# A change to a kernel

A Trainium2 kernel in raw Bass. Each change is traced through the code before it is run; then its result is given, and at the end why.

## The inputs

The reference program's inputs, by name, type and shape:

~~~text
x: float32 [3125, 256]
src: int32 [50000]
dst: int32 [50000]
edge_type_16: int32 [50000]
edge_type_8: int32 [50000]
edge_weight: float32 [50000]
node_type_4: int32 [3125]
L0_gnn_task_embedding: float32 [256]
L0_gnn_edge_emb: float32 [16, 256]
L0_gnn_msg_W: float32 [256, 256]
L0_gnn_msg_b: float32 [256]
L0_gnn_att_W1: float32 [1024, 256]
L0_gnn_att_b1: float32 [256]
L0_gnn_att_W2: float32 [256, 1]
L0_gnn_att_b2: float32 [1]
L0_gnn_edge_scale: float32 []
L0_gnn_ma_W1: float32 [256, 512]
L0_gnn_ma_b1: float32 [512]
L0_gnn_ma_W2: float32 [512, 512]
L0_gnn_ma_b2: float32 [512]
L0_gnn_up_W1: float32 [512, 256]
L0_gnn_up_b1: float32 [256]
L0_gnn_up_W2: float32 [256, 256]
L0_gnn_up_b2: float32 [256]
L0_gnn_ua_W1: float32 [256, 512]
L0_gnn_ua_b1: float32 [512]
L0_gnn_ua_W2: float32 [512, 512]
L0_gnn_ua_b2: float32 [512]
L0_gnn_ln_g: float32 [256]
L0_gnn_ln_b: float32 [256]
L1_gnn_k_linears: float32 [4, 256, 256]
L1_gnn_q_linears: float32 [4, 256, 256]
L1_gnn_v_linears: float32 [4, 256, 256]
L1_gnn_a_linears: float32 [4, 256, 256]
L1_gnn_relation_att: float32 [8, 4, 64, 64]
L1_gnn_relation_msg: float32 [8, 4, 64, 64]
L1_gnn_relation_pri: float32 [8, 4]
L1_gnn_skip: float32 [4]
L2_gnn_W: float32 [8, 256, 64]
L2_gnn_a: float32 [8, 128]
L2_gnn_Wo: float32 [512, 256]
L2_gnn_bo: float32 [256]
L3_gnn_weight: float32 [8, 8192]
~~~

## The kernel

This version passes the check below. Parts that the changes do not touch are left out, as marked.

~~~python
from contextlib import ExitStack
import concourse.bass as bass
from concourse import mybir
F32 = mybir.dt.float32
I32 = mybir.dt.int32
BF16 = mybir.dt.bfloat16
U16 = mybir.dt.uint16
ALU = mybir.AluOpType
ACT = mybir.ActivationFunctionType
AX_X = mybir.AxisListType.X
P = 128
N = 3125
# ... lines 13 to 15 left out
D = 256
KD = D // P
E = 50000
ET = 16
NR = 8
# ... lines 21 to 27 left out
LANES = 8
HALVES = 2
TURN = LANES * HALVES
NCH = -(-(-(-(E + NT * (P - 1)) // P)) // TURN) * TURN
TL = 5
# ... lines 33 to 38 stand in the diff
CP = NCH // CG
BIG = 1e30
EPS = 1e-5
assert NT % TL == 0
class At:
    def __init__(self, i, phase, halves, lane, lanes):
        self.i, self.phase, self.half, self.lane = i, phase, phase % halves, lane
        self.item = i * (lanes * halves) + (phase * lanes + lane)
        self.back = phase // halves
    def turns(self, per, plus):
        return self.i * per + (self.back * per + plus)
class Steps:
    def __init__(self, b, name, lanes, halves=1, skewed=False, last_first=False):
        self.last_first = last_first
        if lanes == TL:
            before, b.node_steps = b.node_steps, self
            self.lane = before.lane if before else [b.sem(f"node_lane{j}") for j in range(lanes)]
# ... lines 56 to 59 left out
    def add(self, engine, run, after=None, apart=False, side=False, early=False):
        self.list.append((engine, self.n, run, after, apart, side, early))
        self.n += not side
        return self.n
    def reached(self, at, n):
        return at.i * (self.n * self.halves) + (self.base + self.n * at.phase + n + 1)
    def open_lanes(self, name, eng):
        if name == self.list[0][0]:
            for lane in self.lane:
                eng.sem_inc(lane, 1)
# ... lines 70 to 77 left out
    def queue(self, name, eng, i, phases=(0, 1, -1)):
# ... lines 79 to 82 left out
        for half in range(self.halves):
            for k in range(n_steps):
                for engine, n, run, after, apart, side, early in (reversed(self.list) if self.last_first else self.list):
                    for j, lane in enumerate(self.lane):
                        phase = half - (k < lag[j])
                        now = k - lag[j] + (n_steps if k < lag[j] else 0)
                        if engine != name or n != now + side or phase not in phases:
                            continue
# ... lines 91 to 94 left out
                        if apart:
                            eng.sem_inc(self.ticks, 1)
# ... lines 97 to 99 left out
class Build:
    def __init__(self, nc, ins, out, ctx):
# ... lines 102 to 112 stand in the diff
        self.iota = sb("iota", [P, P])
        self.iota_b = sb("iota_b", [P, P], BF16)
# ... lines 115 to 118 left out
        self.ps = self.ctx.enter_context(nc.psum_tensor("ps", [P, 8, BANK], F32))
    def sb(self, name, shape, dt=F32, ctx=None):
        return (ctx or self.ctx).enter_context(self.nc.sbuf_tensor(name, shape, dt))
    def sem(self, name):
        return self.ctx.enter_context(self.nc.semaphore(name))
# ... lines 124 to 130 left out
    def turned(self, lane, n=P):
        return self.ps[0:n, lane, 0:P // 2].bitcast(BF16)
# ... lines 133 to 148 left out
BLK = 16
# ... lines 150 to 152 left out
        sb = lambda n, s, d=F32: b.sb(n, s, d, ctx)
# ... lines 154 to 157 left out
        self.before, self.above = sb("before_p", [P, P], BF16), sb("above", [P, P])
        self.part_f, self.total = b.part_f, sb("total", [P, NT])
# ... lines 160 to 163 left out
        sb = lambda n, s, d=F32: b.sb(n, s, d, self.ctx)
        self.rows = sb("rows", [P, RC], I32)
        self.turn = sb("turn", [P, 2, BLK, 2, NT], BF16)
        flat, at = spare.rearrange("p a n -> p (a n)"), 2 * BLK * 2 * NT
# ... lines 168 to 178 left out
def lo_one_hots(e, b, r, blk):
    n, c0 = columns_of(blk), blk * BLK
    return e.tensor_tensor(r.lo_hot[:, blk % 2, 0:n, :], b.iota_b[:, :].unsqueeze(1).to_broadcast([P, n, P]),
                           r.lo_b[:, c0:c0 + n].unsqueeze(2).to_broadcast([P, n, P]), ALU.is_equal)
def sort_edges(b, r, load_more):
    nc, ins, ps = b.nc, b.ins, b.ps
# ... lines 185 to 187 left out
    with ExitStack() as own, nc.Block() as block:
        sb = lambda n, s, d=F32: b.sb(n, s, d, own)
# ... lines 190 to 205 left out
        def _(e):
# ... lines 207 to 214 left out
            for j, s in enumerate(b.stored):
                t0, t1 = j * TL, min(j * TL + NT // TL, NT - 1)
# ... lines 217 to 243 left out
        def _(e):
# ... lines 245 to 292 left out
            H = ps[:, 4, 0:BLK * NT].rearrange("d (j t) -> d t j", j=BLK)
# ... lines 294 to 341 left out
class Ranking:
    def __init__(self, b, r):
        self.b, self.r = b, r
        sem = lambda n: b.sem(f"rank_{n}")
# ... lines 346 to 353 left out
    def sync(self, e):
        r = self.r
        for blk in range(N_BLK):
            n, c0 = columns_of(blk), blk * BLK
# ... lines 358 to 395 left out
    def vector(self, e):
        b, r = self.b, self.r
        def choose(blk):
            n, c0, h = columns_of(blk), blk * BLK, blk % 2
# ... lines 400 to 427 left out
        for blk in range(N_BLK):
            n, c0, h = columns_of(blk), blk * BLK, blk % 2
# ... lines 430 to 482 left out
def node_pass(b, steps, before={}, after={}):
# ... lines 484 to 510 left out
    nc, ins, ps = b.nc, b.ins, b.ps
    steps = Steps(b, "film", 1)
    ld = b.sem("film_loaded")
    sb = lambda n, s, d=F32: b.sb(n, s, d, own)
# ... lines 515 to 554 left out
        for m, (out, add) in enumerate(((r0_t, msg_c), (ce_t, att_c))):
# ... lines 556 to 604 left out
def turn_tile(b, steps, xt, x_t, engine="scalar"):
    def turn(e, at):
        for k in range(KD):
            last = e.transpose(b.ps[:, at.lane, k * P:(k + 1) * P], xt(at)[:, k * P:(k + 1) * P], b.ident[:, :])
        return last
# ... lines 610 to 615 left out
class SlotRows:
    def __init__(self, b, own):
# ... lines 618 to 620 left out
        self.turned, self.kept, self.stored = (b.sem(f"slots_{n}") for n in ("turned", "kept", "stored"))
    def tensor(self, e):
# ... lines 623 to 628 left out
        last.then_inc(self.turned, 1)
    def vector(self, e):
        e.wait_ge(self.turned, 1)
        for bank, kept in ((5, self.kept_rows[0]), (6, self.kept_rows[1])):
            e.tensor_copy(kept[:, :, :], self.b.ps[0:CP, bank, :].rearrange("c (g q) -> c g q", g=CG)).then_inc(self.kept, 1)
    def sync(self, e):
        for n, (dram, kept) in enumerate(((self.dst, self.kept_rows[0]), (self.kind, self.kept_rows[1]))):
            e.wait_ge(self.kept, n + 1)
# ... lines 637 to 665 stand in the diff
    def sync(self, e):
        for g in range(NCH // GRP_T):
            if g >= 2:
                e.wait_ge(self.hot_t_made, 2 * (g - 1))
            for t, dram, parts in ((self.dst_row, self.slot_rows.dst, P), (self.type_row, self.slot_rows.kind, 3 * ET)):
                e.dma_start(t[:, g % 2, :, :].rearrange("p c q -> p (c q)"),
                            on_all(dram[g * GRP_T:(g + 1) * GRP_T, :].rearrange("c q -> (c q)"), parts)).then_inc(self.row_in[g % 2], 16)
    def scalar(self, e):
        b, w = self.b, self.w
        for t in range(self.PAIRS + 2):
            if t < self.PAIRS:
                e.wait_ge(self.joined, t + 1)
                e.activation(self.z[:, t % 3, :, :], self.z[:, t % 3, :, :], ACT.Gelu).then_inc(self.active, 1)
            if t < 2:
                continue
            g = (t - 2) // 2
            if t % 2 == 0:
                e.wait_ge(self.dotted, GRP_H * (g + 1))
                e.activation(self.bend[:, g % 3, :], self.dots[:, g % 3, :], ACT.Tanh, bias=w.att_b2[:, :]).then_inc(self.scaled, 1)
                e.wait_ge(self.scaled, 2 * g + 1)
# ... lines 686 to 695 stand in the diff
        return self.b.ps[:, 2 + g % 2, 0:GRP_H * P // 2].bitcast(BF16).rearrange("p (c q) -> p c q", c=GRP_H)
    def tensor(self, e):
        b, w = self.b, self.w
        regs, at = [e.alloc_register(f"edge0_t{j}") for j in range(8)], []
        def fetch(p):
            nonlocal at
            if p >= len(self.FETCH):
                e.wait_ge(self.joined, p - len(self.FETCH) + 1)
            for n in (2 * p, 2 * p + 1):
                if n % GRP_T == 0:
                    e.wait_ge(self.hot_t_made, 2 * (n // GRP_T + 1))
                    e.load(regs, b.tile_of[0:1, n:n + GRP_T])
                    at = [e.snap(r, min_val=0, max_val=NT - 1) for r in regs]
                half, k = n // GRP_T % 2, n % GRP_T
                out = b.ps[:, self.FETCH[p % 2], n % 2 * D:(n % 2 + 1) * D]
                row = b.tile(self.parts, at[k])
# ... lines 712 to 722 stand in the diff
                    e.wait_ge(self.weighted, GRP_H * (g - 1))
# ... lines 724 to 748 stand in the diff
                            ).then_inc(self.hot_t_made, 1)
        def add(n):
            nonlocal at
# ... lines 752 to 771 stand in the diff
                e.tensor_tensor(self.z[:, t % 3, :, :], b.ps[:, self.FETCH[t % 2], :].rearrange("p (c f) -> p c f", c=2),
                                self.rows[:, s:s + 2, 0:D], ALU.add).then_inc(self.joined, 1)
            if t % 2 and t < self.PAIRS:
                g = t // 2
                s = g * GRP_H % self.RING
                kind = b.met[:, g * GRP_H:(g + 1) * GRP_H, R_TYPE:R_TYPE + 1].bitcast(F32)
                e.tensor_tensor(self.rows[:, s:s + GRP_H, 2 * D:2 * D + ET], b.iota[:, 0:ET].unsqueeze(1).to_broadcast([P, GRP_H, ET]),
                                kind.to_broadcast([P, GRP_H, ET]), ALU.is_equal).then_inc(self.kinds, 1)
            if 1 <= t <= self.PAIRS:
                p = t - 1
                g = p // 2
                e.wait_ge(self.active, p + 1)
                if p % 2 == 0 and g >= 3:
                    e.wait_ge(self.scaled, 2 * (g - 3) + 1)
                for k in range(2):
                    z = self.z[:, p % 3, k, :]
# ... lines 788 to 796 stand in the diff
            block.sync(self.sync)
# ... lines 798 to 800 left out
def layer0(b):
    nc, ins = b.nc, b.ins
    with ExitStack() as ctx:
        sb = lambda n, s, d=F32, c=ctx: b.sb(n, s, d, c)
# ... lines 805 to 820 left out
        with ExitStack() as own:
            st, x_t = b.sb("stage0", [P, TL, 2 * D], F32, own), b.sb("x_t0", [P, TL, KD, P], F32, own)
            rows = SlotRows(b, own)
            steps, stored, was = Steps(b, "pre0", TL, skewed=True), b.stored, b.stores
            b.stores += 16 * (NT // TL)
            steps.add("scalar", lambda e, at: e.copy(st[:, at.lane, D:2 * D], b.tile(b.xs, at.item)), apart=True,
                      after=lambda e, at: e.wait_ge(stored[at.lane], at.turns(16, was)))
# ... lines 828 to 848 left out
            node_pass(b, steps, before={
# ... lines 850 to 852 left out
                after={"sync": lambda e: (rows.sync(e), b.wait_stores(e)), "tensor": rows.tensor, "vector": rows.vector})
# ... lines 854 to 857 left out
        with ExitStack() as own:
# ... lines 859 to 918 left out
            steps.add("vector", lambda e, at: e.tensor_tensor(Y(at), Y(at), xt[:, at.lane, :], ALU.add))
# ... lines 920 to 926 stand in the diff
class Segments:
    def __init__(self, b, ctx, slot_rows):
        sb = lambda n, s, d=F32: b.sb(n, s, d, ctx)
        self.seams, self.whole, self.through = (sb(n, [H2, NCH], BF16) for n in ("seams", "whole", "through"))
        self.opens = sb("opens", [H2, NW])
# ... lines 932 to 942 stand in the diff
    def tensor(self, e, b):
# ... lines 944 to 947 left out
        last.then_inc(self.turned, 1)
    def sem(self, name):
        if name not in self.sems:
            self.sems[name] = self.b.sem(f"attend_{name}")
        return self.sems[name]
    def open_tables(self, b, own):
        sb = lambda n, s, d=F32: b.sb(n, s, d, own)
# ... lines 955 to 957 left out
        self.first, self.last, self.local_f = (sb(f"seg_{k}", [H2, NCH]) for k in ("first", "last", "open"))
    def vector(self, e, b):
        kept, n = self.kept, [0]
        key, segs, same = self.key, self.segs, self.same
        def step(last, wait=True):
# ... lines 963 to 968 left out
        e.wait_ge(self.turned, 1)
# ... lines 970 to 988 left out
    def sync(self, e):
# ... lines 990 to 995 left out
        for h, dram in self.masks.items():
            rows = dram.rearrange("(g p h) f -> h p g f", g=CG, h=h)
            for k in range(h):
                e.dma_start(rows[k], flat).then_inc(self.stored, 16)
# ... lines 1000 to 1005 left out
class Attend:
    def __init__(self, b, seg, own, name, heads, acc, table, word, stride, parts, lent=0):
        sb = lambda n, s, d=F32: b.sb(f"{name}_{n}", s, d, own)
        sem = seg.sem
# ... lines 1010 to 1015 stand in the diff
        self.own_rows, self.lent_rows = sb("rows", [P, RING - lent, stride]), None
# ... lines 1017 to 1020 left out
        self.dst_row, self.hot_t = sb("dst_row", [P, 2, GRP_T, P], BF16), sb("hot_t", [P, 4, GRP_T, P], BF16)
        self.hot = sb("hot", [P, 2, GRP_H, P])
# ... lines 1023 to 1029 left out
        self.onto, self.lead, self.past, self.tail = (sb(n, [H, WIN]) for n in ("onto", "lead", "past", "tail"))
        self.last_in, self.first_last = sb("last_in", [H, WIN]), sb("first_last", [H, 2, WIN])
# ... lines 1032 to 1049 stand in the diff
    def slot(self, n):
        return n % RING
    def rows(self, s, n=1):
        own = RING - self.lent
        part, at = (self.own_rows[:, :, :], s) if s < own else (self.lent_rows, s - own)
        return part[:, at:at + n, :]
    def row(self, n, a, z):
        return self.rows(self.slot(n))[:, :, a:z].rearrange("p a b -> p (a b)")
    def pieces(self, w):
        out, k = [], 0
        while k < WIN:
            s = self.slot(w * WIN + k)
            end = RING - self.lent if s < RING - self.lent else RING
# ... lines 1063 to 1065 left out
        return out
    def gpsimd(self, e):
# ... lines 1068 to 1074 stand in the diff
                                 ).then_inc(self.seg.arrived[self.slot(n)], 16)
    def put_away(self, e):
        e.dma_start(self.kept_xs, self.b.xs[:, :, :].rearrange("p t f -> p (t f)")).then_inc(self.away, 16)
    def lend(self, e, n):
        if n == RING - self.lent:
# ... lines 1080 to 1086 stand in the diff
        return self.b.ps[:, self.HOT, 0:GRP_H * P // 2].bitcast(BF16).rearrange("p (c q) -> p c q", c=GRP_H)
    def sync(self, e):
        seg, H = self.seg, self.heads
        for w in range(NW):
# ... lines 1091 to 1093 left out
            e.dma_start(self.mask[:, w % 2, :, :].rearrange("r m q -> r (m q)"),
                        seg.masks[H][r0:r0 + WIN * H, :]).then_inc(self.mask_in[w % 2], 16)
            for g in range(w * WIN // GRP_T, (w + 1) * WIN // GRP_T):
                if g >= 2:
                    e.wait_ge(self.hot_t_made, self.g0 + g - 1)
                e.dma_start(self.dst_row[:, g % 2, :, :].rearrange("p c q -> p (c q)"),
                            on_all(seg.dst_rows[g * GRP_T:(g + 1) * GRP_T, :].rearrange("c q -> (c q)"))).then_inc(self.row_in[g % 2], 16)
    def constants_vector(self, e):
        b, H, R = self.b, self.heads, self.rows_n
        rows = self.to_rows[:, :].rearrange("h (k j) -> h k j", j=H)
# ... lines 1104 to 1121 left out
    def vector(self, e):
        b, seg, H, R = self.b, self.seg, self.heads, self.rows_n
        regs = [e.alloc_register(f"{self.name}_v{j}") for j in range(8)]
        at = {}
        self.constants_vector(e)
# ... lines 1127 to 1133 stand in the diff
            if n % 8 == 0:
                at["slots"] = self.slots(e, regs, n)
            tile = b.tile(self.acc, at["slots"][n % 8])
            if n % WIN == 0:
                w = n // WIN
                e.wait_ge(self.scale_out, self.w0 + w + 1)
                if n:
# ... lines 1141 to 1147 stand in the diff
        def chain(w, i, late):
            def step(name, last):
# ... lines 1150 to 1155 left out
            seams, whole, through = (t[0:H, w * WIN:(w + 1) * WIN] for t in (seg.seams, seg.whole, seg.through))
            mask = lambda m: self.mask[:, w % 2, m, :]
            at = (i, late)
            if at == (9, True):
                e.wait_ge(self.mask_in[w % 2], 16 * ((self.w0 + w) // 2 + 1))
                e.wait_ge(self.turned, self.w0 + w + 1)
# ... lines 1162 to 1183 left out
                step("past", e.tensor_tensor(self.past[:, 0:WIN - 1], self.lead[:, 1:WIN], seams[:, 1:WIN], ALU.add))
# ... lines 1185 to 1221 left out
        for w in range(NW + 1):
            for i in range(WIN):
# ... lines 1224 to 1232 left out
                if w < NW:
                    if i == 1:
                        turned_hot(w * WIN // GRP_T + 1)
# ... lines 1236 to 1238 left out
                if i == 13 and w + 1 < NW:
                    turned_hot((w + 1) * WIN // GRP_T)
        add(NCH - 2)
        add(NCH - 1)
    def scalar(self, e):
# ... lines 1244 to 1251 stand in the diff
                n = WIN * (w - 1) + i
                if n >= 0:
# ... lines 1254 to 1258 left out
                if w < NW and i == 15:
# ... lines 1260 to 1265 left out
    def tensor(self, e):
        b, H, R = self.b, self.heads, self.rows_n
        regs = [e.alloc_register(f"{self.name}_t{j}") for j in range(8)]
        self.at = {}
        self.constants_tensor(e)
        def turn_hot(g):
            e.wait_ge(self.hot_made, self.c0 // GRP_H + g)
# ... lines 1273 to 1279 stand in the diff
                e.wait_ge(self.hot_made, (self.c0 + n) // GRP_H + 1)
# ... lines 1281 to 1287 stand in the diff
            if i == 8:
                e.wait_ge(self.scored, self.scored_by(w))
                e.transpose(b.ps[0:R, self.TURN, 0:P], self.score[:, :], b.ident[:, :]).then_inc(self.turned, 1)
# ... lines 1291 to 1299 left out
        def scale_up(w):
            small = b.ps[:, self.SMALL, :]
            if w:
                e.wait_ge(self.rescaled, self.w0 + w)
# ... lines 1304 to 1306 left out
        def fetch_pair(w, j):
# ... lines 1308 to 1331 stand in the diff
            @block.sync
# ... lines 1333 to 1341 left out
class Attend1(Attend):
    name = "a1"
    TURN, SMALL, BACK, HOT = 4, 5, 6, 7
# ... lines 1345 to 1352 stand in the diff
        return self.rows(s, m)[:, :, 2 * D:2 * D + H1]
    def scores_of(self, t, k, m):
        return t[:, k * H1:(k + m) * H1].rearrange("p (s h) -> p s h", h=H1)
    def fetch(self, e, n, hot_t, tile):
        pair = n // 2
        if n % 2 == 0:
            e.wait_ge(self.hot_t_made, (self.c0 + n) // GRP_T + 1)
            if pair >= 2:
                e.wait_ge(self.product, pair - 1)
        out = self.b.ps[:, pair % 2, n % 2 * D:(n % 2 + 1) * D]
# ... lines 1363 to 1370 stand in the diff
        s = self.slot(n)
        for m in (n, n + 1):
# ... lines 1373 to 1379 stand in the diff
        if j == 0 and w:
# ... lines 1381 to 1387 left out
    def weigh_scalar(self, e, n):
        row = self.row(n, 0, self.stride)
        for h in range(H1):
            value = row[:, D + h * DK:D + (h + 1) * DK]
            last = e.mul(value, value, row[:, 2 * D + h:2 * D + h + 1])
        last.then_inc(self.weighed, 1)
    def sum_up(self, e, n, hot):
        return e.matmul(self.b.ps[:, 2 + n % 2, 0:D + H1], hot, self.row(n, D, 2 * D + H1), start=True, stop=True)
# ... lines 1396 to 1401 left out
class Attend2(Attend):
    name = "a2"
    TURN, SMALL, BACK, HOT = 6, 7, 6, 1
# ... lines 1405 to 1412 stand in the diff
        return self.rows(s, m).rearrange("p s (g x) -> p s g x", g=G2)[:, :, :, 0:MH]
    def scores_of(self, t, k, m):
        return t[:, k * H2:(k + m) * H2].rearrange("p (s g h) -> p s g h", g=G2, h=MH)
    def fetch(self, e, n, hot_t, tile):
        if n % 2 == 0:
            e.wait_ge(self.hot_t_made, (self.c0 + n) // GRP_T + 1)
            if n % WIN == 0 and n:
                e.wait_ge(self.product, n // WIN)
        row = self.b.tile(self.parts, tile)
# ... lines 1422 to 1435 stand in the diff
        last.then_inc(self.product, 1)
        e.wait_ge(self.product, w + 1)
        e.scalar_tensor_tensor(self.score[:, :], self.total[:, :], 0.2, self.total[:, :], ALU.mult, ALU.max).then_inc(self.scored, 1)
# ... lines 1439 to 1454 left out
    def sum_up(self, e, n, hot):
        for g in range(G2):
            last = e.matmul(self.b.ps[:, 2 + 2 * (n % 2) + g, 0:GW2], hot, self.group(n, g), start=True, stop=True)
        return last
    def add_up(self, e, tile, n):
        both = tile.rearrange("p (g x) -> p g x", g=G2)
        at = 2 + 2 * (n % 2)
# ... lines 1462 to 1483 left out
def relation_tables(b, steps, x_t, weights, stage, stored, table, seen):
    first, per = seen
    half = NR // 2
    for n, (o, g) in enumerate((o, g) for o in range(KD) for g in range(2)):
# ... lines 1488 to 1490 left out
        def evacuate(e, at, o=o, g=g, engine=engine):
# ... lines 1492 to 1494 left out
        steps.add(engine, evacuate,
                  after=(lambda e, at: e.wait_ge(stored[at.lane], at.turns(per, first))) if n < 2 else None)
    def store(e, at):
        rows = table.rearrange("(r n) f -> n r f", r=NR)
# ... lines 1499 to 1516 left out
def layer1(b, w2, seg):
    nc, ins = b.nc, b.ins
    with ExitStack() as ctx:
        sb = lambda n, s, d=F32, c=ctx: b.sb(n, s, d, c)
# ... lines 1521 to 1523 left out
        with ExitStack() as own:
# ... lines 1525 to 1596 left out
            def turned(e, at):
                for m, wt in enumerate((wk, wv)):
                    for o in range(KD):
                        out = b.ps[:, at.lane, (m * KD + o) * P:(m * KD + o + 1) * P]
                        for n, (ty, k) in enumerate((ty, k) for ty in range(NTY) for k in range(KD)):
                            last = e.matmul(out, wt[:, ty, k, o * P:(o + 1) * P], x_ty[:, at.lane, ty, k, :],
                                            start=(n == 0), stop=(n == NTY * KD - 1))
                return last
# ... lines 1605 to 1649 left out
        sb = lambda n, s, d=F32: b.sb(n, s, d, ctx)
# ... lines 1651 to 1698 left out
def layer2(b, w2, w3, seg):
    nc, ins = b.nc, b.ins
    dst_score, table, wo, bo = w2.dst_score, w2.table, w2.wo, w2.bo
    with ExitStack() as ctx:
        sb = lambda n, s, d=F32, c=ctx: b.sb(n, s, d, c)
# ... lines 1704 to 1708 left out
        with ExitStack() as own:
# ... lines 1710 to 1717 left out
            def turn(e, at):
                for k in range(W2 // P):
                    last = e.transpose(b.ps[:, at.lane, k * P:(k + 1) * P], an[:, at.lane, k * P:(k + 1) * P], b.ident[:, :])
                return last
# ... lines 1722 to 1756 left out
class Relations:
    RING = LANES * HALVES
    BANKS = 8
# ... lines 1760 to 1776 stand in the diff
    def scalar(self, e):
        b = self.b
# ... lines 1779 to 1787 stand in the diff
        for n in range(NCH):
            e.wait_ge(self.weighted, self.c0 + n + 1)
# ... lines 1790 to 1797 stand in the diff
        e.memset(self.acc[:, :, :], 0.0).then_inc(self.opened, 1)
        for n in range(NCH + 2 * lag):
            if n < NCH and n % GRP_H == 0:
                g = n // GRP_H
                if g >= 2:
                    e.wait_ge(self.weighted, self.c0 + (g - 1) * GRP_H)
                dst = b.met[:, n:n + GRP_H, R_DST:R_DST + 1].bitcast(F32)
                e.tensor_tensor(self.hot[:, g % 2, :, :], b.iota[:, :].unsqueeze(1).to_broadcast([P, GRP_H, P]),
                                dst.to_broadcast([P, GRP_H, P]), ALU.is_equal).then_inc(self.hot_made, 1)
            m = n - 2 * lag
            if m < 0:
                continue
# ... lines 1810 to 1812 left out
            if m == 0:
# ... lines 1814 to 1820 stand in the diff
        with self.b.nc.Block() as block:
# ... lines 1822 to 1828 left out
        sb = lambda n, s, d=F32, c=ctx: b.sb(n, s, d, c)
# ... lines 1830 to 1844 left out
def graph_layers(nc, ins, out):
    with ExitStack() as ctx:
# ... lines 1847 to 1850 left out
        seg, w2 = Segments(b, ctx, slot_rows), Layer2(b, ctx)
# ... lines 1852 to 1879 left out
~~~

## The check

Each version is built for the chip and then run in the instruction-level simulator with its race detector on. The run must end, and the outputs must be finite and agree with the reference within bounds. A version can fail by a data race, a semaphore race, a deadlock, NaN or inf, wrong values, a read of memory that it has not written, or a refusal by the build. The simulator fills memory that was never written with NaN and refuses most reads of bytes that still belong to an earlier tile. The race detector takes semaphore waits and drains, with what follows from them, as order. Queue order serves between TensorE's matmuls and transposes, except in the row-tile case below; on another engine it does not order a compute instruction's write after an earlier compute instruction's read, whatever the distance. It also counts as data races, when nothing orders them, two engines on one PSUM bank and 32-partition quadrant, reads included; two matmuls from different row tiles of one tiling mode into one bank and quadrant; and two Pool instructions in which different Q7 cores both read or both write the same 16 partitions, the cores being counted from each operand's start partition. A wait on an engine's compute instruction covers its earlier compute instructions. Most reads of SBUF or PSUM bytes last written under another tensor's name are refused, padding included.

## Change 1, to the kernel above

~~~diff
--- before.py
+++ after.py
@@ -33,6 +33,7 @@
 BANK = 512
 REC = 8
 R_SRC, R_REL, R_DST, R_TYPE, R_W, R_KEY = range(6)
+RING = 36
 GRP_T = 8
 GRP_H = 4
 CG = 4
@@ -102,11 +103,11 @@
         self.nc, self.ins, self.out, self.ctx = nc, ins, out, ctx
         sb = self.sb
         self.ticks, self.node_steps = self.sem("ticks"), None
-        self.arrived = [[self.sem(f"rows{h}{j}") for j in range(LANES)] for h in range(HALVES)]
-        self.past = 0
+        self.arrived = [self.sem(f"slot{k}") for k in range(RING)]
+        self.past = [0] * RING
         self.stored, self.stores = [self.sem(f"stored{j}") for j in range(TL)], 16
         self.s_met = self.sem("records_on_chip")
-        self.weighted, self.summed, self.added = (self.sem(f"sum_{n}") for n in ("weighted", "summed", "added"))
+        self.weighted, self.added = (self.sem(f"sum_{n}") for n in ("weighted", "added"))
         self.met = sb("met", [P, NCH, REC], I32)
         self.tile_of = sb("tile_of", [1, NCH], I32)
         self.xs = sb("xs", [P, NT, D])
@@ -637,29 +638,36 @@
             e.dma_start(dram.rearrange("(g p) q -> p g q", g=CG), kept[:, :, :]).then_inc(self.stored, 16)
         e.wait_ge(self.stored, 32)
 class Messages:
-    RING = LANES * HALVES
+    RING = 24
+    LAG = 4
     FETCH = (0, 1)
     AHEAD = 2 * GRP_H
     PAIRS = NCH // 2
     def __init__(self, b, own, acc, table, parts, w, slot_rows):
         sem, sb = (lambda n: b.sem(f"edge0_{n}")), (lambda n, s, d=F32: b.sb(f"{n}0", s, d, own))
         self.b, self.acc, self.table, self.parts, self.w, self.slot_rows = b, acc, table, parts, w, slot_rows
-        self.arrived = [s for half in b.arrived for s in half]
-        self.before = b.past
-        b.past += -(-NCH // self.RING)
+        self.arrived, self.before = b.arrived, b.past
+        b.past = [n + len(range(k, NCH, self.RING)) for k, n in enumerate(b.past)]
+        b.past[self.RING:] = self.before[self.RING:]
         self.rows = sb("rows_in", [P, self.RING, 2 * D + ET])
         self.dst_row, self.type_row = sb("dst_row", [P, 2, GRP_T, P], BF16), sb("type_row", [3 * ET, 2, GRP_T, P], BF16)
         self.hot_t, self.kind_t = sb("hot_t", [P, 2, GRP_T, P], BF16), sb("kind_t", [3 * ET, 2, GRP_T, P], BF16)
         self.z, self.hot_w = sb("z", [P, 3, 2, D]), sb("hot_w", [P, self.AHEAD, P])
         self.dots, self.bend, self.weight = (sb(n, [P, 3, GRP_H]) for n in ("dots", "bend", "weight"))
         self.row_in = [sem("row_in0"), sem("row_in1")]
-        self.hot_t_made, self.fetched, self.joined, self.active = sem("hot_t_made"), sem("fetched"), sem("joined"), sem("active")
-        self.dotted, self.scaled, self.turned, self.kinds = sem("dotted"), sem("scaled"), sem("turned"), sem("kinds")
-        self.weighted, self.summed, self.added = b.weighted, b.summed, b.added
+        self.hot_t_made, self.joined, self.active = sem("hot_t_made"), sem("joined"), sem("active")
+        self.dotted, self.scaled, self.kinds = sem("dotted"), sem("scaled"), sem("kinds")
+        self.turns, self.weighted, self.added = sem("turns"), b.weighted, b.added
+    def fetched(self, p):
+        return p + 1
+    def turned(self, g):
+        return 2 * g + 3
+    def summed(self, n):
+        return n // 2 + self.LAG + 2
     def gpsimd(self, e):
         for n in range(NCH):
             if n >= self.RING and n % 2 == 0:
-                e.wait_ge(self.summed, n - self.RING + 2)
+                e.wait_ge(self.turns, self.summed(n - self.RING + 1))
             e.indirect_dma_start(self.rows[:, n % self.RING, 0:2 * D], None, self.table,
                                  bass.IndirectOffsetOnAxis(ap=self.b.met[:, n, R_SRC:R_SRC + 1], axis=0)
                                  ).then_inc(self.arrived[n % self.RING], 16)
@@ -686,10 +694,10 @@
                 e.activation(self.weight[:, g % 3, :], self.bend[:, g % 3, :], ACT.Identity, scale=w.scale[:, :],
                              bias=b.ones[:, 0:1]).then_inc(self.scaled, 1)
                 e.wait_ge(self.scaled, 2 * g + 2)
-                e.wait_ge(self.turned, g + 1)
+                e.wait_ge(self.turns, self.turned(g))
             for n in (2 * (t - 2), 2 * (t - 2) + 1):
                 if n >= self.AHEAD:
-                    e.wait_ge(self.summed, n - self.AHEAD + 1)
+                    e.wait_ge(self.turns, self.summed(n - self.AHEAD))
                 e.mul(self.hot_w[:, n % self.AHEAD, :], self.turned_hot(g)[:, n % GRP_H, :],
                       self.weight[:, g % 3, n % GRP_H:n % GRP_H + 1]).then_inc(self.weighted, 1)
     def turned_hot(self, g):
@@ -712,11 +720,9 @@
                 for m in range(3):
                     e.matmul(out, self.hot_t[:, half, k, :], row[:, m * D:(m + 1) * D], start=(m == 0), stop=False)
                 last = e.matmul(out, self.kind_t[:, half, k, :], w.ce3[:, :], start=False, stop=True)
-            last.then_inc(self.fetched, 1)
-        fetch(0)
-        for t in range(self.PAIRS + 3):
-            if t + 1 < self.PAIRS:
-                fetch(t + 1)
+            return last
+        fetch(0).then_inc(self.turns, 1)
+        for t in range(self.PAIRS + self.LAG):
             if t % 2 and t < self.PAIRS:
                 g = t // 2
                 if g >= 2:
@@ -724,25 +730,25 @@
                 for k in range(GRP_H):
                     n = g * GRP_H + k
                     last = e.transpose(self.turned_hot(g)[:, k, :], self.hot_t[:, n // GRP_T % 2, n % GRP_T, :], b.ident_b[:, :])
-                last.then_inc(self.turned, 1)
-            if t < 3:
-                continue
-            for n in (2 * (t - 3), 2 * (t - 3) + 1):
+            for n in (2 * (t - self.LAG), 2 * (t - self.LAG) + 1) if t >= self.LAG else ():
                 e.wait_ge(self.weighted, n + 1)
                 if n % GRP_H == 0:
                     e.wait_ge(self.kinds, n // GRP_H + 1)
                 if n >= 4:
                     e.wait_ge(self.added, n - 3)
-                e.matmul(b.ps[:, 4 + n % 4, 0:D + ET], self.hot_w[:, n % self.AHEAD, :],
-                         self.rows[:, n % self.RING, D:2 * D + ET], start=True, stop=True).then_inc(self.summed, 1)
+                last = e.matmul(b.ps[:, 4 + n % 4, 0:D + ET], self.hot_w[:, n % self.AHEAD, :],
+                                self.rows[:, n % self.RING, D:2 * D + ET], start=True, stop=True)
+            if t + 1 < self.PAIRS:
+                last = fetch(t + 1)
+            last.then_inc(self.turns, 1)
     def vector(self, e):
         b, w = self.b, self.w
         regs, at = [e.alloc_register(f"edge0_v{j}") for j in range(8)], []
         def turned_hots(g):
             e.wait_ge(self.row_in[g % 2], 32 * (g // 2 + 1))
             if g >= 2:
-                e.wait_ge(self.fetched, (g - 1) * GRP_T // 2)
-                e.wait_ge(self.turned, (g - 1) * GRP_T // GRP_H)
+                e.wait_ge(self.turns, self.fetched((g - 1) * GRP_T // 2 - 1))
+                e.wait_ge(self.turns, self.turned((g - 1) * GRP_T // GRP_H - 1))
             e.tensor_scalar(self.hot_t[:, g % 2, :, :], self.dst_row[:, g % 2, :, :], b.part_f[:, :], None, ALU.is_equal
                             ).then_inc(self.hot_t_made, 1)
             e.tensor_scalar(self.kind_t[:, g % 2, :, :], self.type_row[:, g % 2, :, :], b.part_type[0:3 * ET, :], None, ALU.is_equal
@@ -752,20 +758,20 @@
             if n % 8 == 0:
                 e.load(regs, b.tile_of[0:1, n:n + 8])
                 at = [e.snap(r, min_val=0, max_val=NT - 1) for r in regs]
-            e.wait_ge(self.summed, n + 1)
+            e.wait_ge(self.turns, self.summed(n))
             if n:
                 e.wait_ge(self.added, n)
             tile = b.tile(self.acc, at[n % 8])
             e.tensor_tensor(tile, tile, b.ps[:, 4 + n % 4, 0:D + ET], ALU.add).then_inc(self.added, 1)
         turned_hots(0)
         e.memset(self.acc[:, :, :], 0.0)
-        for t in range(self.PAIRS + 4):
+        for t in range(self.PAIRS + self.LAG + 1):
             if t % 4 == 1 and t // 4 + 1 < NCH // GRP_T:
                 turned_hots(t // 4 + 1)
             if t < self.PAIRS:
                 for n in (2 * t, 2 * t + 1):
-                    e.wait_ge(self.arrived[n % self.RING], 16 * (self.before + n // self.RING + 1))
-                e.wait_ge(self.fetched, t + 1)
+                    e.wait_ge(self.arrived[n % self.RING], 16 * (self.before[n % self.RING] + n // self.RING + 1))
+                e.wait_ge(self.turns, self.fetched(t))
                 if t >= 3:
                     e.wait_ge(self.dotted, 2 * (t - 2))
                 s = 2 * t % self.RING
@@ -788,9 +794,9 @@
                     c = 2 * (p % 2) + k
                     e.tensor_tensor_reduce(z, z, w.att2[:, :], 1.0, 0.0, ALU.mult, ALU.add,
                                            self.dots[:, g % 3, c:c + 1]).then_inc(self.dotted, 1)
-            if t >= 4:
-                add(2 * (t - 4))
-                add(2 * (t - 4) + 1)
+            if t > self.LAG:
+                add(2 * (t - self.LAG - 1))
+                add(2 * (t - self.LAG - 1) + 1)
     def launch(self):
         with self.b.nc.Block() as block:
             block.gpsimd(self.gpsimd)
@@ -920,7 +926,6 @@
             norm_steps(b, steps, Y, lambda at: b.tile(b.xs, at.item), stat)
             node_pass(b, steps)
         return rows
-RING = 36
 WIN = 16
 NW = NCH // WIN
 assert NW * WIN == NCH and CG * CP == NCH and RING % 2 == 0
@@ -932,11 +937,8 @@
         self.masks = {h: b.dram(f"masks{h}", [NCH * h, 4 * P], BF16) for h in (H1, H2)}
         self.dst_rows = slot_rows.dst
         self.ends = b.dram("chunk_ends", [3, NCH])
-        shared = [s for half in b.arrived for s in half]
-        self.arrived = shared + [b.sem(f"slot{k}") for k in range(len(shared), RING)]
-        self.before = [b.past] * len(shared) + [0] * (RING - len(shared))
-        self.uses = [2 * len(range(k, NCH, RING)) for k in range(len(shared))]
-        b.past = [b.past + n for n in self.uses]
+        self.arrived, self.before = b.arrived, b.past
+        b.past = [n + 2 * len(range(k, NCH, RING)) for k, n in enumerate(b.past)]
         self.passes, self.sems = 0, {}
         self.b = b
         self.turned, self.kept, self.stored, self.back = (b.sem(f"segments_{n}") for n in ("turned", "kept", "stored", "back"))
@@ -1010,6 +1012,7 @@
         self.b, self.seg, self.heads, self.acc, self.table, self.word = b, seg, heads, acc, table, word
         self.parts, self.rows_n = parts, WIN * heads
         self.c0, self.w0, self.g0 = seg.passes * NCH, seg.passes * NW, seg.passes * NCH // GRP_T
+        self.t0 = seg.passes * (len(self.FIRST_ROUND) + NW * WIN + 1)
         seg.passes += 1
         R, H = self.rows_n, heads
         self.width = table.shape[1]
@@ -1032,18 +1035,27 @@
         self.fall, self.keep_r, self.diag = sb("fall", [H, 1]), sb("keep_r", [H, 1]), sb("diag", [H, H])
         self.open_hot, self.other = sb("open_hot", [H, P]), sb("other", [H, P])
         self.row_in, self.mask_in = [sem("row_in0"), sem("row_in1")], [sem("mask_in0"), sem("mask_in1")]
-        self.hot_t_made, self.fetched, self.hot_out = sem("hot_t_made"), sem("fetched"), sem("hot_out")
+        self.hot_t_made, self.turns = sem("hot_t_made"), sem("turns")
         self.scored, self.product = b.sem(f"{name}_scored"), b.sem(f"{name}_product")
         self.turned, self.ends_out, self.spread, self.turned_back, self.scale_out = (
             sem(n) for n in ("turned", "ends_out", "spread", "turned_back", "scale_out"))
         self.chain, self.exped, self.kept_r = sem("chain"), sem("exped"), sem("kept_r")
         self.hot_made, self.weighed, self.weighed_v = sem("hot_made"), sem("weighed"), sem("weighed_v")
-        self.summed, self.added, self.rescaled = sem("summed"), sem("added"), sem("rescaled")
+        self.added, self.rescaled = sem("added"), sem("rescaled")
         self.prep = b.sem(f"{name}_constants")
     STEPS = ("run", "most", "ends_in", "open", "carry", "onto", "lead", "past", "tail", "last_in", "through", "first",
              "picked", "edge", "most_1", "most_2", "fall", "below", "diag")
     def chained(self, w, name):
         return (self.w0 + w) * len(self.STEPS) + self.STEPS.index(name) + 1
+    FIRST_ROUND = tuple(range(7)) + (13, 15)
+    def turn(self, k):
+        return self.t0 + (sum(f <= k for f in self.FIRST_ROUND) if k < WIN else len(self.FIRST_ROUND) + k - WIN + 1)
+    def summed(self, n):
+        return self.turn(n + WIN + 1)
+    def fetched(self, w, j):
+        return self.turn(max(0, w * WIN + j - 1))
+    def hot_out(self, g):
+        return self.turn(g * GRP_H + WIN - GRP_H + 1)
     def here(self, n):
         k = self.slot(n)
         return 16 * (self.seg.before[k] + self.c0 // NCH * len(range(k, NCH, RING)) + n // RING + 1)
@@ -1068,7 +1080,7 @@
         b = self.b
         for n in range(NCH):
             if n >= RING and n % 2 == 0:
-                e.wait_ge(self.summed, self.c0 + n - RING + 2)
+                e.wait_ge(self.turns, self.summed(n - RING + 1))
             self.lend(e, n)
             e.indirect_dma_start(self.row(n, 0, self.width), None, self.table,
                                  bass.IndirectOffsetOnAxis(ap=b.met[:, n, self.word:self.word + 1], axis=0)
@@ -1080,7 +1092,7 @@
             e.wait_ge(self.away, 16)
     def bring_back(self, e):
         last = max(n for n in range(NCH) if self.slot(n) >= RING - self.lent)
-        e.wait_ge(self.summed, self.c0 + last + 1)
+        e.wait_ge(self.turns, self.summed(last))
         e.dma_start(self.b.xs[:, :, :].rearrange("p t f -> p (t f)"), self.kept_xs).then_inc(self.back, 16)
         e.wait_ge(self.back, 16)
     def unturned(self):
@@ -1127,7 +1139,7 @@
         def turned_hot(g):
             e.wait_ge(self.row_in[g % 2], 16 * ((self.g0 + g) // 2 + 1))
             if g >= 4:
-                e.wait_ge(self.hot_out, (self.c0 + (g - 3) * GRP_T) // GRP_H)
+                e.wait_ge(self.turns, self.hot_out((g - 3) * GRP_T // GRP_H - 1))
             e.tensor_scalar(self.hot_t[:, g % 4, :, :], self.dst_row[:, g % 2, :, :], b.part_f[:, :], None, ALU.is_equal
                             ).then_inc(self.hot_t_made, 1)
         def add(n):
@@ -1141,7 +1153,7 @@
                     e.wait_ge(self.added, self.c0 + n)
                 self.rescale(e, tile, b.ps[:, self.SMALL, 128:128 + H]).then_inc(self.rescaled, 1)
                 e.wait_ge(self.rescaled, self.w0 + w + 1)
-            e.wait_ge(self.summed, self.c0 + n + 1)
+            e.wait_ge(self.turns, self.summed(n))
             if n % WIN:
                 e.wait_ge(self.added, self.c0 + n)
             self.add_up(e, tile, n).then_inc(self.added, 1)
@@ -1244,8 +1256,8 @@
         H = self.heads
         def hot_rows(g):
             if g >= 2:
-                e.wait_ge(self.summed, self.c0 + (g - 1) * GRP_H)
-            e.wait_ge(self.hot_out, self.c0 // GRP_H + g + 1)
+                e.wait_ge(self.turns, self.summed((g - 1) * GRP_H - 1))
+            e.wait_ge(self.turns, self.hot_out(g))
             e.copy(self.hot[:, g % 2, :, :], self.unturned()).then_inc(self.hot_made, 1)
         for w in range(NW + 1):
             for i in range(WIN):
@@ -1273,7 +1285,7 @@
             for k in range(GRP_H):
                 n = g * GRP_H + k
                 last = e.transpose(self.unturned()[:, k, :], self.hot_t[:, n // GRP_T % 4, n % GRP_T, :], b.ident_b[:, :])
-            last.then_inc(self.hot_out, 1)
+            return last
         def total(n):
             e.wait_ge(self.weighed, self.c0 + n + 1)
             if n % GRP_H == 0:
@@ -1281,7 +1293,7 @@
             self.wait_weighed_v(e, n)
             if n >= 2:
                 e.wait_ge(self.added, self.c0 + n - 1)
-            self.sum_up(e, n, self.hot[:, n // GRP_H % 2, n % GRP_H, :]).then_inc(self.summed, 1)
+            return self.sum_up(e, n, self.hot[:, n // GRP_H % 2, n % GRP_H, :])
         def chain(w, i):
             small = b.ps[:, self.SMALL, :]
             flat = lambda t: t[:, :, :].rearrange("r a k -> r (a k)")
@@ -1308,24 +1320,28 @@
             for m in (w * WIN + 2 * j, w * WIN + 2 * j + 1):
                 if m % 8 == 0:
                     self.at = self.slots(e, regs, m)
-                self.fetch(e, m, self.hot_t[:, m // GRP_T % 4, m % GRP_T, :], self.at[m % 8])
+                last = self.fetch(e, m, self.hot_t[:, m // GRP_T % 4, m % GRP_T, :], self.at[m % 8])
+            return last
         fetch_pair(0, 0)
         for w in range(NW + 1):
             for i in range(WIN):
-                n = WIN * (w - 1) + i
+                n, last = WIN * (w - 1) + i, None
+                if n % GRP_H == 1 and 0 <= n // GRP_H + 1 < NCH // GRP_H:
+                    last = turn_hot(n // GRP_H + 1)
+                if w < NW and i < 7:
+                    last = fetch_pair(w, i + 1)
+                if i == 15 and w + 1 < NW:
+                    last = fetch_pair(w + 1, 0)
                 if n >= 1:
-                    total(n - 1)
-                if n % GRP_H == 1 and 0 <= n // GRP_H + 1 < NCH // GRP_H:
-                    turn_hot(n // GRP_H + 1)
-                if w < NW and i < 7:
-                    fetch_pair(w, i + 1)
-                if i == 15 and w + 1 < NW:
-                    fetch_pair(w + 1, 0)
+                    last = total(n - 1)
+                if last:
+                    last.then_inc(self.turns, 1)
+                assert bool(last) == (w > 0 or i in self.FIRST_ROUND)
                 if w < NW:
                     chain(w, i)
                 if n >= 0 and i == 0:
                     scale_up(w - 1)
-        total(NCH - 1)
+        total(NCH - 1).then_inc(self.turns, 1)
     def launch(self, also_sync=None, done_sync=None, before_vector=None):
         with self.b.nc.Block() as block:
             block.gpsimd(self.gpsimd)
@@ -1345,8 +1361,6 @@
     def __init__(self, b, seg, own, acc, table, q_parts):
         super().__init__(b, seg, own, self.name, H1, acc, table, R_REL, 2 * D + H1, q_parts, lent=12)
         self.prod = b.sb("a1_prod", [P, 2, 2, D], F32, own)
-    def fetched_by(self, n):
-        return (self.c0 + n) // 2
     def scored_by(self, w):
         return (w + 1) * (WIN // 2)
     def weights(self, s, m):
@@ -1363,8 +1377,7 @@
         row = self.b.tile(self.parts, tile)
         for k in range(3):
             last = e.matmul(out, hot_t, row[:, k * D:(k + 1) * D], start=(k == 0), stop=(k == 2))
-        if n % 2:
-            last.then_inc(self.fetched, 1)
+        return last
     def score_vector(self, e, w, j):
         b, pair = self.b, w * WIN // 2 + j
         n = 2 * pair
@@ -1373,7 +1386,7 @@
             e.wait_ge(self.seg.arrived[self.slot(m)], self.here(m))
         if pair >= 2:
             e.wait_ge(self.scored, pair - 1)
-        e.wait_ge(self.fetched, self.fetched_by(n + 2))
+        e.wait_ge(self.turns, self.fetched(w, j))
         e.tensor_tensor(self.prod[:, pair % 2, :, :], b.ps[:, pair % 2, :].rearrange("p (c f) -> p c f", c=2),
                         self.rows(s, 2)[:, :, 0:D], ALU.mult).then_inc(self.product, 1)
         e.wait_ge(self.product, pair + 1)
@@ -1405,8 +1418,6 @@
     def __init__(self, b, seg, own, acc, table, parts):
         super().__init__(b, seg, own, self.name, H2, acc, table, R_SRC, G2 * GW2, parts, lent=12)
         self.total = b.sb("a2_total", [P, WIN * H2], F32, own)
-    def fetched_by(self, n):
-        return (self.c0 + n) // 2
     def scored_by(self, w):
         return w + 1
     def weights(self, s, m):
@@ -1422,14 +1433,13 @@
         k = n % WIN
         for p in range(3):
             last = e.matmul(self.b.ps[:, 0, k * H2:(k + 1) * H2], hot_t, row[:, p * H2:(p + 1) * H2], start=(p == 0), stop=(p == 2))
-        if n % 2:
-            last.then_inc(self.fetched, 1)
+        return last
     def score_vector(self, e, w, j):
         for m in (w * WIN + 2 * j, w * WIN + 2 * j + 1):
             e.wait_ge(self.seg.arrived[self.slot(m)], self.here(m))
         if j < WIN // 2 - 1:
             return
-        e.wait_ge(self.fetched, self.fetched_by((w + 1) * WIN))
+        e.wait_ge(self.turns, self.fetched(w, j))
         for k, m, s in self.pieces(w):
             last = e.tensor_tensor(self.scores_of(self.total, k, m), self.scores_of(self.b.ps[:, 0, 0:WIN * H2], k, m),
                                    self.weights(s, m), ALU.add)
@@ -1760,17 +1770,16 @@
     def __init__(self, b, own, acc, table):
         sem, sb = (lambda n: b.sem(f"sum3_{n}")), (lambda n, s, d=F32: b.sb(n, s, d, own))
         self.b, self.acc, self.table = b, acc, table
-        self.arrived = [s for half in b.arrived for s in half]
-        self.before = b.past
+        self.arrived, self.before = b.arrived, b.past
         self.rows = sb("rows_in3", [P, self.RING, D])
-        self.hot, self.hot_w = sb("hot3", [P, 2, GRP_H, P]), sb("hot_w3", [P, GRP_H, P])
+        self.hot, self.hot_w = sb("hot3", [P, 2, GRP_H, P]), sb("hot_w3", [P, 2, GRP_H, P])
         self.hot_made = sem("hot_made")
-        self.weighted, self.summed, self.added, self.c0 = b.weighted, b.summed, b.added, NCH
-        self.opened = sem("opened")
+        self.weighted, self.added, self.c0 = b.weighted, b.added, NCH
+        self.summed, self.opened = sem("groups_summed"), sem("opened")
     def gpsimd(self, e):
         for n in range(NCH):
             if n >= self.RING and n % GRP_H == 0:
-                e.wait_ge(self.summed, self.c0 + n - self.RING + GRP_H)
+                e.wait_ge(self.summed, (n - self.RING) // GRP_H + 1)
             e.indirect_dma_start(self.rows[:, n % self.RING, :], None, self.table,
                                  bass.IndirectOffsetOnAxis(ap=self.b.met[:, n, R_REL:R_REL + 1], axis=0)
                                  ).then_inc(self.arrived[n % self.RING], 16)
@@ -1779,9 +1788,9 @@
         for n in range(NCH):
             if n % GRP_H == 0:
                 e.wait_ge(self.hot_made, n // GRP_H + 1)
-            if n >= GRP_H:
-                e.wait_ge(self.summed, self.c0 + n - GRP_H + 1)
-            e.mul(self.hot_w[:, n % GRP_H, :], self.hot[:, n // GRP_H % 2, n % GRP_H, :],
+                if n >= 2 * GRP_H:
+                    e.wait_ge(self.summed, n // GRP_H - 1)
+            e.mul(self.hot_w[:, n // GRP_H % 2, n % GRP_H, :], self.hot[:, n // GRP_H % 2, n % GRP_H, :],
                   b.met[:, n, R_W:R_W + 1].bitcast(F32)).then_inc(self.weighted, 1)
     def tensor(self, e):
         b = self.b
@@ -1790,8 +1799,10 @@
             e.wait_ge(self.arrived[n % self.RING], 16 * (self.before[n % self.RING] + n // self.RING + 1))
             if n >= self.BANKS:
                 e.wait_ge(self.added, self.c0 + n - self.BANKS + 1)
-            e.matmul(b.ps[:, n % self.BANKS, 0:D], self.hot_w[:, n % GRP_H, :], self.rows[:, n % self.RING, :],
-                     start=True, stop=True).then_inc(self.summed, 1)
+            last = e.matmul(b.ps[:, n % self.BANKS, 0:D], self.hot_w[:, n // GRP_H % 2, n % GRP_H, :], self.rows[:, n % self.RING, :],
+                            start=True, stop=True)
+            if n % GRP_H == GRP_H - 1:
+                last.then_inc(self.summed, 1)
     def vector(self, e):
         b, lag = self.b, GRP_H
         regs, at = [e.alloc_register(f"sum3_v{j}") for j in range(8)], []
@@ -1814,7 +1825,7 @@
                 e.wait_ge(self.opened, 1)
             else:
                 e.wait_ge(self.added, self.c0 + m)
-            e.wait_ge(self.summed, self.c0 + m + 1)
+            e.wait_ge(self.summed, m // GRP_H + 1)
             tile = b.tile(self.acc, at[m % 8])
             e.tensor_tensor(tile, tile, b.ps[:, m % self.BANKS, 0:D], ALU.add).then_inc(self.added, 1)
     def launch(self):
~~~

### Trace

1. Hunks in order.
 - `RING = 36` moves above `Build`.
 - `Build`: `arrived` becomes 36 flat semaphores, `past` a list of 36; `b.summed` goes.
 - `Messages`: row ring 16 to 24, `LAG = 4`; semaphores fetched, turned and summed become one, `turns`, with index methods; gpsimd, scalar and vector waits are rewritten; tensor order becomes transposes, sums, fetch, one increment per trip.
 - `Segments`: takes `b.arrived` and `b.past` whole.
 - `Attend`: fetched, hot_out and summed become `turns` with base `t0`; tensor order becomes turn_hot, fetch, total.
 - `Attend1`, `Attend2`: `fetch` returns its matmul; `fetched_by` goes.
 - `Relations`: `hot_w3` gets two groups; `summed` counts groups of 4.

2. Constants. NT = 25, so E + 25·127 = 53175, 416 chunks after rounding to 16. PAIRS = 208, NW = 26, and NCH // GRP_H = 104.

3. `Messages` counts. `fetch(0).then_inc` gives 1, and trip t ends at t+2. Fetch p runs in trip p-1, so p+1: matches `fetched`. Transposes of g run in trip 2g+1, so 2g+3: matches `turned`. Chunk n runs in trip n//2+4, so n//2+6: matches `summed`. Does every trip have a `last`? Trips 0 to 206 end with a fetch; 207 to 211 end with a sum. The last chunk, 415, is in trip 211, value 213 = 207+6. The counts hold.

4. Can `Messages` deadlock, with fetch now behind the sums? Trip t waits `weighted` 2t-6, made by scalar trip t-2. That trip needs `joined` t-1, from vector trip t-2, which needs `fetched(t-2)` = t-1, the end of tensor trip t-3. Fetch t+1 waits `joined` t, vector trip t-1, needing tensor trip t-2. `added` n-3 with n = 2t-7 is 2t-10; vector trip t-1 has added 2(t-6)+2 = 2t-10. Scalar trip t = 2g+2 waits `turned(g)` = t+1, tensor trip t-1, whose weighted need is 2t-8, scalar trip t-3. Vector `add` at trip t waits t+1, tensor trip t-1. Kinds g come at vector trip 2g+1, needed at tensor trip 2g+4. Every edge points backwards, and the tail does too: vector trip 212 waits 213.

5. `turned_hots(g)` at vector trip 4g-3 waits 4(g-1) and 2(2g-3)+3 = 4g-3, that is tensor trip 4g-5. It overwrites the half of group g-2, last fetched as pair 4g-5 (value 4g-4) and last transposed as group 2g-3. Both readers are covered, and the `joined` value that trip 4g-5 needs is an earlier one.

6. Row slots in a ring of 24. Gpsimd at n = 24 waits `summed(1)` = 6, trip 4, which sums chunks 0 and 1; then chunk 25 reuses slot 1 under the same wait. In general slot reuse waits tensor trip n/2-8 while vector needs that row at trip n/2. Kinds written by vector over slots `s:s + GRP_H`: 24 is a multiple of 4, so no wrap. The old readers are chunks up to 4g-21; vector at trip 2g+1 has already waited for sums up to 4g-9. No write overtakes a read.

7. Scalar's own buffers: queue order would not protect `weight[g % 3]` from its earlier muls. Before writing group g, scalar has waited `summed(4g-9)`; that matmul followed `weighted` 4g-8, so group g-3's muls are done. `hot_w` slot n%8 waits `summed(n - self.AHEAD)`, the previous reader. PSUM: fetch p waits `joined` p-1, so bank p%2 was read; transposes wait `weighted` GRP_H*(g-1), so bank 2+g%2 is free; sums wait `added` n-3. Each bank change of hands has its wait.

8. `arrived` bookkeeping. `self.arrived, self.before = b.arrived, b.past` keeps the old list, because the next line rebinds `b.past`. Slots 0 to 7 get 18 uses, 8 to 23 get 17, and `b.past[self.RING:] = self.before[self.RING:]` restores 0 for 24 to 35. `here` then indexes `before[k]` with k below 36, and `Relations` already indexes by slot. A slot left uncounted would have let a wait pass early; none is.

9. `Attend` counts. At w = 0, n = i-16. turn_hot runs where n%4 == 1 and n//4+1 >= 0: only i = 13 gives 0. Fetches run at i = 0..6 and 15. That is `FIRST_ROUND`, 9 trips. At w = 1, i = 0, n = 0 there is no total, but a fetch sets `last`. For w = 26 totals 399 onward always run. Per pass 9 + 416 + 1 increments, equal to the step in `t0`, which is read before `seg.passes += 1`.

10. Indices. total(n) runs at k = n+17: `turn(n + WIN + 1)`. For n = 415, 9+432-16+1 = 426, the final increment. turn_hot(g) runs at n = 4g-3, k = 4g+13, equal to `g * GRP_H + WIN - GRP_H + 1`; g = 0 gives 8, the trip at i = 13. Pair (w, j) is fetched at k = 16w+j-1. `fetch_pair(0, 0)` has no increment: is pair 0 covered? `max(0, …)` makes it wait for trip 0, which carries pair 1 and has no product wait, so nothing loops back.

11. Does `Attend` deadlock now that total's signal follows turn_hot and fetch? turn_hot(g) waits `hot_made` g; the total(4g-4) in that trip waits the same count. `Attend1` fetch of pair 8w+i+1 waits the product of pair (w, i-1); its rows up to 16w+2i-1 need gpsimd waits back to k = 16w+2i-20, earlier for i <= 6. `Attend2` at i = 15 waits the whole product of that window, whose last row needs `summed` of a chunk 20 to 21 behind. hot_t groups come from vector `i == 1` and `i == 13`, which wait k = 16w-7 and 16w+1. The scalar and vector loop heads that place scoring and hot_rows are left out; old order already put turn_hot and fetch behind the same trip's total, so the merged signal adds only the waits listed here.

12. `Attend` reuse. hot_t slot g%4 held group g-4, whose last transpose group is 2g-7 = (g-3)*2-1, the one awaited. `hot` waits `summed((g - 1) * GRP_H - 1)`, last chunk of g-2. Gpsimd waits `summed(n - RING + 1)`, both slots of the pair. HOT bank rewrites wait `hot_made`. These close.

13. `Relations`. Scalar at group g >= 2 waits `summed` g-1, so group g-2 has left `hot_w3` slot g%2. Gpsimd at n = 16 waits 1, chunks 0 to 3. Vector at m waits m//4+1; can the group's last matmul, n = 4g+3, wait on that add? It needs `added` 4g-4, only chunks of earlier groups. Hot groups run two ahead of adds. Chunk 415 gives 104 and vector awaits 104. No cycle.

14. Space and semaphores. The ring adds 8·528·4 = 16896 B per partition and `hot_w3` 2048 B. From the printed and shape-implied tensors of layer 0 (xs 25600, met 13312, rows 50688, four one-hot tables 16384, z 6144, hot_w 4096, plus acc and parts) the sum looks some tens of KiB short of 208 KiB, though it cannot be formed fully. Semaphore count falls. Whether a left-out line still uses `summed` as a semaphore cannot be seen.

15. Weighing. The waits keep or widen what they covered, since each `turns` increment sits on the last TensorE instruction of its trip, and the Trainium skill states that matmuls complete in program order. The riskiest new access is the 24-slot row DMA, closed by `e.wait_ge(self.turns, self.summed(n - self.RING + 1))`. Residual risk lies in layer 0 space and the hidden placement of scalar steps. The forecast is that the version passes.

Verdict before the run: it passes the check (chance of passing: 82 in 100).

### Result

The version passed the check. It also gave the right result on a Trainium2 chip.

## Why change 1 passed

A near version failed with a semaphore race:

~~~text
SemaphoreRace: PE (I-41631) increments semaphore 215:attend_turns from 7 to 8 and is not ordered after DVE (I-33656)'s wait for it >= 6, which can be met by PE (I-41586) (incremented it to 6) and also by this update: on hardware the wait may pass after either.
~~~

From that version to this one (the hunks that bear on the fault; 12 others are left out):

~~~diff
--- before.py
+++ after.py
@@ -1015,5 +1013,5 @@
         self.parts, self.rows_n = parts, WIN * heads
         self.c0, self.w0, self.g0 = seg.passes * NCH, seg.passes * NW, seg.passes * NCH // GRP_T
-        self.t0 = seg.passes * ((NW + 1) * WIN + 1)
+        self.t0 = seg.passes * (len(self.FIRST_ROUND) + NW * WIN + 1)
         seg.passes += 1
         R, H = self.rows_n, heads
@@ -1050,10 +1048,13 @@
     def chained(self, w, name):
         return (self.w0 + w) * len(self.STEPS) + self.STEPS.index(name) + 1
+    FIRST_ROUND = tuple(range(7)) + (13, 15)
+    def turn(self, k):
+        return self.t0 + (sum(f <= k for f in self.FIRST_ROUND) if k < WIN else len(self.FIRST_ROUND) + k - WIN + 1)
     def summed(self, n):
-        return self.t0 + n + WIN + 2
+        return self.turn(n + WIN + 1)
     def fetched(self, w, j):
-        return self.t0 + max(1, w * WIN + j)
+        return self.turn(max(0, w * WIN + j - 1))
     def hot_out(self, g):
-        return self.t0 + g * GRP_H + WIN - 2
+        return self.turn(g * GRP_H + WIN - GRP_H + 1)
     def here(self, n):
         k = self.slot(n)
@@ -1336,6 +1337,5 @@
                 if last:
                     last.then_inc(self.turns, 1)
-                else:
-                    e.sem_inc(self.turns, 1)
+                assert bool(last) == (w > 0 or i in self.FIRST_ROUND)
                 if w < NW:
                     chain(w, i)
~~~

The weak place is the first round of `Attend.tensor`. At w = 0 only trips i = 0 to 6, 13 and 15 run `turn_hot` or `fetch_pair`, and none runs `total`. The other seven reach the increment with `last` as None, so no instruction can carry it; the transpose that `chain` issues at i = 8 comes after that point.

The near version filled those with `e.sem_inc(self.turns, 1)`. Trips 0 to 6 raise `attend_turns` to 7; trip 7 has n = -9, no `turn_hot`, no fetch, so its bare increment takes it from 7 to 8. That matches the message's PE update. The DVE wait for 6 is likely `fetched(0, 6)`, `max(1, 6)`, in `Attend1.score_vector`. The Trainium skill's PSUM page says a sequencer-only instruction waits for earlier ones to be dispatched, not completed. The bare update can therefore arrive as one of the first six while fetch matmuls are in flight.

This version removes that update and counts only real trips: `FIRST_ROUND`, `turn(k)`, the new `t0`, and `assert bool(last) == (w > 0 or i in self.FIRST_ROUND)`. `fetched(0, 6)` is `turn(5)` = 6, and update 8 now rides on the transpose at i = 13. Every `turns` increment is engine-attached, and the PSUM page says matmuls complete in program order.

The trace in hindsight. The forecast was right. Step 9 decided it, listing the nine first-round trips and matching them to `FIRST_ROUND`; step 15 adds that each increment sits on a TensorE instruction. Neither says what a bare increment on an empty trip would do, and step 15 names the row DMA as the riskiest place.

Step 11 is false in "a chunk 20 to 21 behind": the last row, 16w+15, has its slot freed under the wait for chunk 16w-21, which is 36 behind that row and 19 behind the chunk summed in that trip, 16w-2. The conclusion stands.

Step 15 is false for `Attend` in "the last TensorE instruction of its trip": `chain(w, i)` and `scale_up(w - 1)` come after the increment, and `chain` issues a transpose at i = 8. The increment still follows the transposes, fetches and sums that it counts, so the order it gives them holds.

Step 14's space estimate was a guess over unprinted tensors, and step 11 left hidden loop heads open. The pass settles space, hidden uses of the removed semaphores and those loop heads.

To carry over. When several TensorE counts are merged into one per-trip semaphore, check each trip that issues none of the counted engine instructions: a bare sequencer increment there is not ordered with matmuls in flight, so the index formula must skip such trips unless that increment is ordered after the waits it could meet or after the increments they count.
